# Residual grouped-query attention over a paged key-value cache with rotary embedding

A Trainium2 kernel in raw Bass, and a series of changes to it. Each change is traced through the code, then its result is given.

The kernel runs 64 units (8 key heads times 8 batch rows) as a software pipeline, with one program per engine inside `nc.Block()` and semaphores as the only ordering between them. In period i of the first loop the engines project queries and keys for unit j = i + 1, score unit i, multiply probabilities by values for unit w = i - 1 and project the output of unit o = i - 2; that loop covers periods -1 to 8 and a second loop the rest. TensorE does projections, transposes, scores and `times_v` into the PSUM tensors `S`, `T`, `O`, `Q`, `KV` and `Y`, while ScalarE and VectorE split operands into a high and a low part and perform the softmax. GpSimd gathers value rows, computes the norm scales, normalises probabilities and, in `values`, scales each value tile by a power of two that `v_exponent` derives from `v_total`. Buffers rotate by unit (`raw_v` over 3 slots, `vh` and `vl` over 2), and the reuse of these waits on a semaphore count that names an earlier unit.

## The inputs

The reference program's inputs, by name, type and shape:

~~~text
x: float32 [8, 128, 512]
itok_B_0_15: int32 [8]
itok_Bx16_0_63: int32 [8, 16]
itok_B_207_1644: int32 [8]
L0_cond_weight: float32 [16, 512, 512]
L1_cond_Wq: float32 [4096, 512]
L1_cond_Wk: float32 [1024, 512]
L1_cond_Wv: float32 [1024, 512]
L1_cond_Wo: float32 [512, 4096]
L1_cond_q_norm_w: float32 [128]
L1_cond_k_norm_w: float32 [128]
L1_cond_k_cache: float32 [64, 32, 8, 128]
L1_cond_v_cache: float32 [64, 32, 8, 128]
~~~

## The kernel

This version passes the check below. Parts that the changes do not touch are left out, as marked.

~~~python
from contextlib import ExitStack
import numpy as np
import concourse.bass as bass
from concourse import mybir
F32 = mybir.dt.float32
F32R = mybir.dt.float32r
BF16 = mybir.dt.bfloat16
F16 = mybir.dt.float16
I32 = mybir.dt.int32
ALU = mybir.AluOpType
ACT = mybir.ActivationFunctionType
P = 128
NB = 8
NK = 8
G = 4
HID = 512
D = 128
NT = 4
NPG = 16
PSZ = 32
KEYS = 640
NU = NB * NK
EPS = 1e-6
WC = 512
NWC = 10
NWH = 14
NWL = 15
N_WARM = 34
N_FILL = (5, 9)
MAGIC = 12582912.0
MASKED = 1e30
# ... lines 32 to 34 left out
HALF_PI = 1.5707963267948966
PI_IN = 3.1415925
ANG_SIN, ANG_COS = 7, 9
ROPE_DVE = 13
ROOT_D = float(np.sqrt(D))
T_BANK = (0, 1, 0, 0, 1)
NL = NB + 1
NA = 8
LAST = NU - 1
PS = 4096.0
V_UP = 204.0 * 2 ** 23
V_DOWN = 38.0 * 2 ** 23
RING = 6
COPY_SP = (0, 1, 1, 1, 1, 1, 1, 2, 0, 1, 1, 1, 1, 1)
COPY_ACT = (2, 2, 3, 2, 2, 3, 3, 2, 1, 0, 0, 0, 0, 0)
NGRP = NPG // 4
HI_ACT = {(0, 6): (0, 1), (0, 7): (1, 0), (0, 8): (1, 1), (0, 9): (1, 1),
          0: (-5, 0), 1: (-4, 0), 2: (-3, 0), 3: (-3, 1), 4: (-2, 0), 5: (-2, 1),
          6: (0, 0), 7: (0, 1), 8: (1, 0), 9: (1, 1)}
LO_DVE = {(0, 6): (1, 0), (0, 7): (1, 1), (0, 9): (2, 0), (1, 4): (-2, 1), (1, 5): (-2, 1)}
LO_POOL = {(0, 8): (1, 1), 0: (-5, 1), 1: (-4, 1), 2: (-3, 1), 3: (-2, 0), 4: (-2, 1),
           5: (-1, 0), 6: (0, 1), 7: (1, 0), 8: (1, 1), 9: (2, 0)}
LOAD_AT = {0: -6, 1: -5, 2: -4, 3: -4, 4: -3, 5: -2, 6: -1, 7: 0, 8: 0, 9: 1}
# ... lines 58 to 74 left out
def build(nc, x, xt, lw, wall, kv, ids_lens, table, pages, qkw, consts, iota, out):
    with ExitStack() as ctx:
        def sb(name, shape, dt=F32):
            return ctx.enter_context(nc.sbuf_tensor(name, shape, dt))
        def pb(name, shape, dt=F32):
            return ctx.enter_context(nc.psum_tensor(name, shape, dt))
        def sem(name):
            return ctx.enter_context(nc.semaphore(name))
        def slots(name, n):
            return [sem(f"{name}{i}") for i in range(n)]
# ... lines 85 to 118 left out
        ptl = sb("ptl", [P, 3, G * P], F16)
        oh = sb("oh", [P, G * P], F32R)
        ol = sb("ol", [P, G * P], F32R)
        ident = sb("ident", [P, P])
        ssq = sb("ssq", [P, 2, 8])
        var = sb("var", [P, 2, 8])
        rst = sb("rst", [P, 2, 8])
        mhalf = sb("mhalf", [P, 8])
        warmed = sb("warmed", [P, 8])
        kmin = sb("kmin", [P, 1])
        nb = sb("nb", [P, 2, G])
        sm = sb("sm", [P, 2, G])
        rc = sb("rc", [P, 2, G])
        il = sb("il", [P, 2 * NB], I32)
        tabb = sb("tabb", [P, NB * NT], I32)
        page = sb("page", [1, NB * NPG + NB], I32)
        cst = sb("cst", [P, 3 + 64])
        rowsb = cst[:, 0:3]
        ilf = sb("ilf", [P, 2 * NB])
# ... lines 138 to 160 left out
        def plane(a):
            return a.bitcast(F16).rearrange("p (k n) -> p k n", n=P)
# ... lines 163 to 166 left out
        def raw_v(u):
            return vraw[:, u % 3, :].rearrange("p (t d) -> p t d", t=NT + 1)
        def v_scale(u):
            return vsc[:, u % 2:u % 2 + 1].bitcast(F32)
        def v_back(u):
            return vrc[:, u % 4:u % 4 + 1].bitcast(F32)
        def plane_tile(u, which, t):
            return planes[place(u)][which].rearrange("p (g t) n -> p g t n", g=G)[:, :, t, :]
        S = pb("S", [P, 2, 512])
        T = pb("T", [P, 2, 512])
        O = pb("O", [P, 512])
        Q = pb("Q", [P, 512])
        KV = pb("KV", [P, 512])
        Y = pb("Y", [P, 512])
        v_total_at = T[:, 0, 0:1]
        d_ids, d_small, d_tab, d_page, d_iota = (sem("d_ids"), sem("d_small"), sem("d_tab"),
                                                 sem("d_page"), sem("d_iota"))
        d_w, d_xt, d_x, d_rawk, d_rawv = (slots("d_w", NWC), slots("d_xt", 2), slots("d_x", 2),
                                          slots("d_rawk", 2), slots("d_rawv", 2))
        d_lw = [slots("d_lwa", 4), slots("d_lwb", 1)]
        d_out = sem("d_out")
        d_copy = slots("d_copy", NB)
        d_k, d_v, d_mask, d_lenc, d_rows = (slots("d_k", 2), slots("d_v", 2), slots("d_mask", 2),
                                            sem("d_lenc"), sem("d_rows"))
        d_t1 = [slots("d_t1a", 2), slots("d_t1b", 2)]
        d_t2 = [slots("d_t2a", 2), slots("d_t2b", 2)]
        c_id0, c_ident, c_mhalf, c_mask_new = (sem("c_id0"), sem("c_ident"), sem("c_mhalf"),
                                               sem("c_mask_new"))
        c_ilf, c_tabf, c_kidx, c_kidx1, c_pos, c_ang, c_sin, c_cos = (
            sem("c_ilf"), sem("c_tabf"), sem("c_kidx"), sem("c_kidx1"), sem("c_pos"), sem("c_ang"), sem("c_sin"),
            sem("c_cos"))
        c_rope, c_ropep, c_ropew, c_lenc, c_rows = (sem("c_rope"), sem("c_ropep"), sem("c_ropew"),
                                                    sem("c_lenc"), sem("c_rows"))
        l_mm, l_add, l_t, l_hi, l_lo = (sem("l_mm"), sem("l_add"), sem("l_t"), sem("l_hi"),
                                        sem("l_lo"))
        w_hi, w_lo = slots("w_hi", NWC), slots("w_lo", NWC)
        p_q, p_kv, p_qt, p_kt, p_s, p_t, p_pv, p_y = (
            sem("p_q"), sem("p_kv"), sem("p_qt"), sem("p_kt"), sem("p_s"), sem("p_t"), sem("p_pv"),
            sem("p_y"))
        a_sqk, a_vn, a_sqq, a_exp, a_kc, a_kn, a_q, a_p, a_o = (
            sem("a_sqk"), sem("a_vn"), sem("a_sqq"), sem("a_exp"), sem("a_kc"), sem("a_kn"),
            sem("a_q"), sem("a_p"), sem("a_o"))
        v_max, v_rc, v_qm1, v_qm2, v_km, v_kadd = (
            sem("v_max"), sem("v_rc"), sem("v_qm1"), sem("v_qm2"), sem("v_km"), sem("v_kadd"))
        v_kn, v_q, v_p, v_o, v_y = sem("v_kn"), sem("v_q"), sem("v_p"), sem("v_o"), sem("v_y")
        g_vhi, g_vlo, g_kc, g_var, g_rst, g_norm = (
            sem("g_vhi"), sem("g_vlo"), sem("g_kc"), sem("g_var"), sem("g_rst"), sem("g_norm"))
        q_added, g_kvar0, g_krst0 = sem("q_added"), sem("g_kvar0"), sem("g_krst0")
        v_sm, a_f1, v_f2 = sem("v_sm"), sem("a_f1"), sem("v_f2")
        c_ones, a_vss, p_vt, v_exp, g_vs, g_vr, g_vm = (
            sem("c_ones"), sem("a_vss"), sem("p_vt"), sem("v_exp"), sem("g_vs"), sem("g_vr"),
            sem("g_vm"))
        a_norm, v_norm = sem("a_norm"), sem("v_norm")
        copy = nc.dram_tensor("cache_rows", (2 * NK, NB, NPG, PSZ * D), F32, kind="Internal").ap()
        mask_rows = nc.dram_tensor("mask_rows", (NB, NT * P), BF16, kind="Internal").ap()
        kt_regs = [nc.sync.alloc_register(f"page{j}") for j in range(4)]
        id_reg = nc.sync.alloc_register("id")
        copy_regs = [nc.scalar.alloc_register(f"copied{j}") for j in range(12)]
        def bc(src, n):
            return src.unsqueeze(0).broadcast_to([P, n])
        def place(u):
            return (u - NA) % 2
        def slot(u, g):
            return G * place(u) + g if u < NA else (G * (u - NA) + g) % RING
        def lower16(u, g):
            part = slice(g % 2 * (KEYS // 2), (g % 2 + 1) * (KEYS // 2))
            return pr[:, slot(u, g - g % 2), part].bitcast(F16)
        def turned_at(u, t):
            if u == LAST:
                return S[:, t - 2, :] if t in (2, 3) else T[:, t % 2, :]
            return T[:, T_BANK[t], :]
        def p_place(parts, u, t):
            if u == LAST:
                return planes[1][parts].rearrange("p k n -> p (k n)")[:, G * P * t:G * P * (t + 1)]
            return (pth, ptl)[parts][:, (5 * u + t) % 3, :]
        def turned_part(u, t):
            return 5 * (NA if u == LAST else u) + t
        def last_o(half):
            return Q[:, 0:256] if half == 0 else S[:, 0, 256:512]
        def last_y(half):
            return KV[:, 0:256] if half == 0 else O[:, 256:512]
        def raw_at(u):
            return u % 2
        def taken(u):
            return 16 * ((u - NA) // 2 + 1)
# ... lines 252 to 277 left out
        def l0_in(b):
            if b == 3:
                return xts3, lws3
            return (xts1, lws1) if b == 1 else (xts, lws)
        def l0_bank(b):
            return Y[:, :] if b <= 3 else KV[:, :]
        def wh_cols(hk, c):
            n = (NWC * hk + c) % NWH
            return slice(n * WC, (n + 1) * WC)
        def wl_cols(hk, c):
            n = (NWC * hk + c) % NWL
            return slice(n * WC, (n + 1) * WC)
        def w_raw(hk, c):
            return wraw[:, wl_cols(hk, c)]
# ... lines 292 to 301 left out
        def x_cols(b):
            return slice(b * P, (b + 1) * P)
        def halves(a):
            return a.rearrange("p (h f) -> p h f", h=2)
        block = ctx.enter_context(nc.Block())
        @block.sync
        def _(e):
# ... lines 309 to 374 left out
            def store(w):
                e.wait_ge(v_y, w + 1)
                e.dma_start(out[w % NB], acc[:, w % NB, :]).then_inc(d_out, 16)
            def next_weights(i):
                for hk, c in at_period(LOAD_AT, i):
                    load_w(hk, c)
            def load_mask(u):
                if u >= 2:
                    e.wait_ge(v_max, 4 * (u - 1))
                e.dma_start(mask[:, u % 2, 0:NT * P], bc(mask_rows[u % NB], NT * P)
                            ).then_inc(d_mask[u % 2], 16)
# ... lines 386 to 434 left out
            for half in range(2):
                e.wait_ge(v_y, NU + half)
                e.dma_start(out[NB - 1, :, 256 * half:256 * half + 256],
                            acc[:, NB - 1, 256 * half:256 * half + 256]).then_inc(d_out, 16)
            e.wait_ge(d_out, 16 * (NB + 1))
        @block.gpsimd
        def _(e):
            def gather_v(v, t):
                hk, b = divmod(v, NB)
                if t == 0:
                    e.wait_ge(c_kidx, 1)
                    if hk == 1:
                        e.wait_ge(c_kidx1, 1)
                    if v >= 3:
                        e.wait_ge(g_vlo, v - 2)
                rows_of = (kidx, kidx1)[hk]
                e.indirect_dma_start(
                    out=raw_v(v)[:, t, :], out_offset=None,
                    in_=kv.rearrange("c a (r d) -> (c a r) d", d=D),
                    in_offset=bass.IndirectOffsetOnAxis(
                        ap=rows_of[:, NT * b + t:NT * b + t + 1], axis=0)
                ).then_inc(d_rawv[v % 2], 16)
            def minus(dst, src, hi):
                return e.tensor_tensor(dst, src, hi.bitcast(F32), ALU.subtract)
            def split_w(period, place):
                for hk, c in at_period(LO_POOL, period, place):
                    e.wait_ge(w_hi[c], hk + 1)
                    minus(wl[:, wl_cols(hk, c)], w_raw(hk, c), wh[:, wh_cols(hk, c)]
                          ).then_inc(w_lo[c], 1)
            def norm(u, g):
                e.wait_ge(v_rc, 2 * u + (2 if g == 3 else 1))
                e.tensor_scalar(pr[:, slot(u, g), :], pr[:, slot(u, g), :], rc[:, u % 2, g:g + 1],
                                1.0, ALU.mult, ALU.mult).then_inc(g_norm, 1)
            def values(u):
                e.wait_ge(v_exp, u + 1)
                e.tensor_scalar(vsc[:, u % 2:u % 2 + 1], vexp[:, u % 2:u % 2 + 1], -1.0, V_UP,
                                ALU.mult, ALU.add).then_inc(g_vs, 1)
                e.tensor_scalar(vrc[:, u % 4:u % 4 + 1], vexp[:, u % 2:u % 2 + 1], 1.0, V_DOWN,
                                ALU.mult, ALU.add).then_inc(g_vr, 1)
                e.wait_ge(g_vs, u + 1)
                e.tensor_scalar(raw_v(u), raw_v(u), v_scale(u), 1.0, ALU.mult, ALU.mult
                                ).then_inc(g_vm, 1)
                if u >= 2:
                    e.wait_ge(p_pv, 5 * (u - 1))
                e.wait_ge(g_vm, u + 1)
                e.tensor_scalar(vh[:, u % 2, :, :], raw_v(u), 1.0, 1.0, ALU.mult, ALU.mult
                                ).then_inc(g_vhi, 1)
                e.wait_ge(g_vhi, u + 1)
                e.tensor_tensor(vl[:, u % 2, :, :], raw_v(u), vh[:, u % 2, :, :], ALU.subtract
                                ).then_inc(g_vlo, 1)
            def keys_lo(j):
                e.wait_ge(a_kc, j + 1)
                if j >= 2:
                    e.wait_ge(p_s, 4 * (j - 1))
                minus(kl[:, j % 2, 0:512], rawk[raw_at(j)], kh[:, j % 2, 0:512]).then_inc(g_kc, 1)
            def q_sum(j):
                e.wait_ge(v_qm2, j + 1)
                e.tensor_tensor(m1[:, :, :], m1[:, :, :], m2[:, :, :], ALU.add).then_inc(q_added, 1)
            def first_key_scale():
                s = slice(G, G + 1)
                e.wait_ge(a_sqk, 1)
                e.tensor_scalar(var[:, 0, s], ssq[:, 0, s], 1.0, D * EPS, ALU.mult, ALU.add
                                ).then_inc(g_kvar0, 1)
                e.wait_ge(g_kvar0, 1)
                e.tensor_tensor(rst[:, 0, s], var[:, 0, s], mhalf[:, s], ALU.pow
                                ).then_inc(g_krst0, 1)
            def scales(j):
                s = slice(0, G + 1 if j else G)
                e.wait_ge(a_sqk, j + 1)
                e.wait_ge(a_sqq, j + 1)
                e.tensor_scalar(var[:, j % 2, s], ssq[:, j % 2, s], 1.0, D * EPS, ALU.mult, ALU.add
                                ).then_inc(g_var, 1)
                e.wait_ge(g_var, j + 1)
                e.tensor_tensor(rst[:, j % 2, s], var[:, j % 2, s], mhalf[:, s], ALU.pow
                                ).then_inc(g_rst, 1)
            def rope_part(n, part):
                src = sn if part < 2 else cs
                wt, scale = ((qw_s, -1.0), (kw_s, ROOT_D))[n]
                half = slice(64 * (part % 2), 64 * (part % 2) + 64)
                dst = tab[:, 2:NB, 2 * n + (part < 2), half]
                wv = wt[:, half].unsqueeze(1).broadcast_to([P, NB - 2, 64])
                e.wait_ge(c_sin if part < 2 else c_cos, 1)
                e.wait_ge(d_small, 16)
                e.tensor_tensor(dst, src[:, 2:NB, :], wv, ALU.mult).then_inc(c_ropew, 1)
                e.wait_ge(c_ropew, {0: 1, 2: 2, 3: 3}[part])
                e.tensor_scalar(dst, dst, -scale if part == 1 else scale, 1.0, ALU.mult,
                                ALU.mult).then_inc(c_ropep, 1)
            e.memset(ident[:, :], 0.0).then_inc(c_id0, 1)
            e.wait_ge(c_id0, 1)
# ... lines 524 to 526 left out
            e.memset(ones[:, :], 1.0).then_inc(c_ones, 1)
            e.memset(mask[:, :, NT * P:KEYS], 0.0).then_inc(c_mask_new, 1)
            e.wait_ge(c_mhalf, 1)
            for t in range(NT):
                gather_v(0, t)
            for t in range(2):
                gather_v(1, t)
            for i in range(-1, NA + 1):
                j = i + 1
                if i > 0:
                    values(i - 1)
                if 1 < j < NL:
                    gather_v(j, 0)
                    gather_v(j, 1)
                split_w(i, 0)
                if i == -1:
                    first_key_scale()
                else:
                    q_sum(j)
                scales(j)
                keys_lo(j)
                if i == -1:
                    gather_v(1, 2)
                    gather_v(1, 3)
                if 1 < j < NL:
                    gather_v(j, 2)
                    gather_v(j, 3)
                if 0 <= i < NA:
                    for g in range(3):
                        norm(i, g)
                split_w(i, 1)
                if i == -1:
                    rope_part(0, 0)
                    rope_part(0, 2)
                    rope_part(0, 3)
                if 0 <= i < NA:
                    norm(i, 3)
            for i in range(NA + 1, NU + 1):
                j, w = i + 1, i - 1
                nxt = j < NU
                split_w(i, 0)
                if nxt:
                    keys_lo(j)
                    q_sum(j)
                if nxt:
                    scales(j)
                values(w)
                split_w(i, 1)
        @block.scalar
        def _(e):
            def rounded(dst, src):
                return e.activation(dst, src, ACT.Copy)
            def split_chunk(hk, c):
                e.wait_ge(d_w[c], 16 * (hk + 1))
                wait_products(e, NWC * hk + c - NWH)
                rounded(wh[:, wh_cols(hk, c)], w_raw(hk, c)).then_inc(w_hi[c], 1)
            def split_w(period, place):
                for hk, c in at_period(HI_ACT, period, place):
                    split_chunk(hk, c)
# ... lines 586 to 602 left out
            def last_output_hi(half):
                e.wait_ge(p_pv, 5 * LAST + 1 + half)
                if half == 0:
                    e.wait_ge(p_y, 4 * LAST)
                    e.wait_ge(g_vr, NU)
                part = slice(256 * half, 256 * half + 256)
                e.activation(oh[:, part], last_o(half), ACT.Copy, scale=v_back(LAST)
# ... lines 610 to 618 left out
            def q_squares(j):
                e.wait_ge(v_qm2, j + 1)
                for r in range(G):
                    part = Q[:, r * D:(r + 1) * D]
# ... lines 623 to 652 left out
            def upper_plane(u, g):
                n = u - NA
                e.wait_ge(v_rc, 2 * (NA + n) + g // 2 + 1)
                if n > 0:
                    e.wait_ge(d_t1[(u - 1) % 2][g // 2], taken(u - 1))
# ... lines 658 to 660 left out
            def norm_last(g):
                e.wait_ge(v_rc, 2 * LAST + 1)
                e.activation(pr[:, slot(LAST, g), :], pr[:, slot(LAST, g), :], ACT.Copy,
                             scale=rc[:, LAST % 2, g:g + 1]).then_inc(a_norm, 1)
# ... lines 665 to 669 left out
            def new_k_hi(j):
                e.wait_ge(p_kt, j + 1)
                rounded(kh[:, j % 2, 512:640], KV[:, 256:384]).then_inc(a_kn, 1)
            def exp(u, g):
                e.wait_ge(v_max, 4 * u + g + 1)
                e.activation(pr[:, slot(u, g), :], pr[:, slot(u, g), :], ACT.Exp,
                             bias=nb[:, u % 2, g:g + 1], scale=-1.0,
                             accum_out=sm[:, u % 2, g:g + 1]).then_inc(a_exp, 1)
# ... lines 678 to 814 left out
        def _(e):
            def minus(dst, src, hi):
                return e.tensor_tensor(dst, src, hi.bitcast(F32), ALU.subtract)
            def less_scaled(dst, src, scale, hi):
                return e.scalar_tensor_tensor(out=dst, in0=src, scalar=scale, in1=hi.bitcast(F32),
                                              op0=ALU.mult, op1=ALU.subtract)
# ... lines 821 to 824 left out
            def split_w(period, place):
                for hk, c in at_period(LO_DVE, period, place):
                    split_chunk(hk, c)
            def rope_part(n, part, rest):
                src = sn if part < 2 else cs
                wt, scale = ((qw_s, -1.0), (kw_s, ROOT_D))[n]
                half = slice(64 * (part % 2), 64 * (part % 2) + 64)
                bs = slice(2, NB) if rest else slice(0, 2)
                e.wait_ge(c_sin if part < 2 else c_cos, 1)
                e.wait_ge(d_small, 16)
                e.scalar_tensor_tensor(
                    out=tab[:, bs, 2 * n + (part < 2), half], in0=src[:, bs, :],
                    scalar=-scale if part == 1 else scale,
                    in1=wt[:, half].unsqueeze(1).broadcast_to([P, NB - 2 if rest else 2, 64]),
                    op0=ALU.mult, op1=ALU.mult).then_inc(c_rope, 1)
            def l0_add(b):
                e.wait_ge(l_mm, b + 1)
                e.wait_ge(d_x[b % 2], 16 * (b // 2 + 1))
                e.tensor_tensor(acc[:, b, :], acc[:, b, :], l0_bank(b), ALU.add
                                ).then_inc(l_add, 1)
# ... lines 845 to 854 left out
            def key_rows_1():
                e.tensor_scalar(kidx1, tabf[:, 0:NT * (NL - NB)], 32.0, rowsb[:, 2:3], ALU.mult, ALU.add
                                ).then_inc(c_kidx1, 1)
            def largest(u, g):
                if g == 0:
                    if u == 0:
                        e.wait_ge(c_mask_new, 1)
                    e.wait_ge(d_mask[u % 2], 16 * (u // 2 + 1))
                    e.wait_ge(g_rst, u + 1)
                h = G * (u - NA) + g - RING
                if h >= 0:
                    if h % 2 == 0:
                        e.wait_ge(d_t2[(NA + h // G) % 2][h % G // 2], taken(NA + h // G))
                    else:
                        e.wait_ge(v_f2, h + 1)
                elif u > NA:
                    e.wait_ge(p_t, 5 * NA)
                elif u >= 2 and g == 0:
                    e.wait_ge(p_t, 5 * (u - 1))
                elif u == 1 and g == 0:
                    e.wait_ge(l_mm, 2)
                elif g == 0:
                    e.wait_ge(c_cos, 1)
                e.wait_ge(p_s, 4 * u + g + 1)
                e.tensor_tensor_reduce(
                    pr[:, slot(u, g), :].rearrange("p (a n) -> p a n", a=2), S[:, :, 0:320],
                    mask[:, u % 2, :].rearrange("p (a n) -> p a n", a=2), rst[:, u % 2, g:g + 1], 3e38,
                    ALU.add, ALU.min, nb[:, u % 2, g:g + 1]).then_inc(v_max, 1)
            def recip(u, gs):
                e.wait_ge(a_exp, 4 * u + gs.stop)
                e.reciprocal(rc[:, u % 2, gs], sm[:, u % 2, gs]).then_inc(v_rc, 1)
            def scaled_recip(u, half):
                gs = slice(2 * half, 2 * half + 2)
                e.wait_ge(a_exp, 4 * u + gs.stop)
                e.tensor_scalar(sm[:, u % 2, gs], sm[:, u % 2, gs], 1.0 / PS, None,
                                ALU.mult).then_inc(v_sm, 1)
                e.wait_ge(v_sm, 2 * (u - NA) + half + 1)
                e.reciprocal(rc[:, u % 2, gs], sm[:, u % 2, gs]).then_inc(v_rc, 1)
            def norm_last(g):
                e.wait_ge(v_rc, 2 * LAST + 2)
                e.tensor_scalar(pr[:, slot(LAST, g), :], pr[:, slot(LAST, g), :],
                                rc[:, LAST % 2, g:g + 1], None, ALU.mult).then_inc(v_norm, 1)
            def lower_plane(u, g):
                e.wait_ge(a_f1, G * (u - NA) + g + 1)
                if g % 2:
                    e.wait_ge(v_f2, G * (u - NA) + g)
                e.scalar_tensor_tensor(
                    out=lower16(u, g), in0=pr[:, slot(u, g), :], scalar=rc[:, u % 2, g:g + 1],
                    in1=upper16[:, g, :], op0=ALU.mult, op1=ALU.subtract).then_inc(v_f2, 1)
            def p_lo(u, t):
                e.wait_ge(a_p, turned_part(u, t) + 1)
                e.scalar_tensor_tensor(out=p_place(1, u, t), in0=turned_at(u, t), scalar=PS,
                                       in1=p_place(0, u, t), op0=ALU.mult, op1=ALU.subtract
                                       ).then_inc(v_p, 1)
            def v_exponent(u):
                e.wait_ge(p_vt, u + 1)
                if u >= 2:
                    e.wait_ge(g_vr, u - 1)
                e.tensor_scalar(vexp[:, u % 2:u % 2 + 1], v_total_at.bitcast(I32), 24, 23,
                                ALU.logical_shift_right, ALU.logical_shift_left).then_inc(v_exp, 1)
            def q_part(v, which):
                return tab[:, v % NB, which, :].unsqueeze(1).broadcast_to([P, G, D])
            def output_lo(o):
                e.wait_ge(a_o, o + 1)
                less_scaled(ol[:, :], O[:, :], v_back(o), oh[:, :]).then_inc(v_o, 1)
            def last_output_lo(half):
                e.wait_ge(a_o, NU + half)
                part = slice(256 * half, 256 * half + 256)
                less_scaled(ol[:, part], last_o(half), v_back(LAST), oh[:, part]).then_inc(v_o, 1)
# ... lines 924 to 928 left out
            def q_products(j):
# ... lines 930 to 936 left out
                e.tensor_tensor(m1[:, :, :], Q[:, :].rearrange("p (r d) -> p r d", r=G),
                                q_part(j, 0), ALU.mult).then_inc(v_qm1, 1)
                if j >= 1:
                    e.wait_ge(q_added, j)
                e.tensor_tensor(m2[:, :, :].rearrange("p r (h f) -> p r h f", h=2)[:, :, ::-1, :],
                                Q[:, :].rearrange("p (r h f) -> p r h f", r=G, h=2),
                                q_part(j, 1).rearrange("p r (h f) -> p r h f", h=2), ALU.mult
                                ).then_inc(v_qm2, 1)
            def first_q_sum():
                e.wait_ge(v_qm2, 1)
                e.tensor_tensor(m1[:, :, :], m1[:, :, :], m2[:, :, :], ALU.add).then_inc(q_added, 1)
            def k_products(j):
                e.wait_ge(a_vn, j + 1)
                if j >= 1:
                    e.wait_ge(p_kt, j)
                if j == 0:
                    e.wait_ge(c_rope, 8)
                e.tensor_tensor(k1[:, :], KV[:, 0:128], tab[:, j % NB, 2, :], ALU.mult)
                e.tensor_tensor(halves(k2[:, :])[:, ::-1, :], halves(KV[:, 0:128]),
                                halves(tab[:, j % NB, 3, :]), ALU.mult).then_inc(v_km, 1)
            def k_sum(j):
                if j:
                    e.wait_ge(g_rst, j + 1)
                else:
                    e.wait_ge(g_krst0, 1)
                e.wait_ge(v_km, j + 1)
                e.tensor_tensor_reduce(k1[:, :], k1[:, :], k2[:, :], rst[:, j % 2, 4:5], 3e38,
                                       ALU.add, ALU.min, kmin[:, :]).then_inc(v_kadd, 1)
            def q_lo(j):
                e.wait_ge(a_q, j + 1)
                minus(ql[:, j % 2, :], T[:, 1, :], qh[:, j % 2, :]).then_inc(v_q, 1)
            def new_k_lo(j):
                e.wait_ge(a_kn, j + 1)
                minus(kl[:, j % 2, 512:640], KV[:, 256:384], kh[:, j % 2, 512:640]
                      ).then_inc(v_kn, 1)
            def add_output(o):
                e.wait_ge(p_y, 4 * o + 4)
                if o < NB:
                    e.wait_ge(l_t, o + 1)
                e.tensor_tensor(acc[:, o % NB, :], acc[:, o % NB, :], Y[:, :], ALU.add
                                ).then_inc(v_y, 1)
# ... lines 978 to 981 left out
            e.tensor_scalar(mask[0:NB, 1, 0:NT * P], iot[:, :], lencf[:, 0:1], MASKED, ALU.is_ge,
                            ALU.mult).then_inc(c_rows, 1)
            e.wait_ge(d_ids, 32)
            e.tensor_copy(ilf[:, :], il[:, :]).then_inc(c_ilf, 1)
            e.wait_ge(c_ilf, 1)
            e.tensor_scalar(posf[:, :], lenf, rowsb[:, 0:1], None, ALU.add).then_inc(c_pos, 1)
            e.wait_ge(c_pos, 1)
            for b in range(NB):
# ... lines 990 to 994 left out
            e.wait_ge(c_ang, 2)
            e.tensor_scalar(rnd, rnd, -MAGIC, None, ALU.add).then_inc(c_ang, 1)
            for i, c in enumerate((TWO_PI_1, TWO_PI_2, TWO_PI_3)):
                e.wait_ge(c_ang, 3 + i)
                e.scalar_tensor_tensor(out=ang, in0=rnd, scalar=-c, in1=ang, op0=ALU.mult,
                                       op1=ALU.add).then_inc(c_ang, 1)
            e.wait_ge(c_ang, 6)
            e.tensor_scalar(ang, ang, PI_IN, -PI_IN, ALU.min, ALU.max).then_inc(c_ang, 1)
            e.wait_ge(c_ang, ANG_SIN)
            e.scalar_tensor_tensor(out=rnd, in0=ang, scalar=-1.0, in1=ang, op0=ALU.mult,
                                   op1=ALU.max).then_inc(c_ang, 1)
            e.wait_ge(c_ang, 8)
            e.tensor_scalar(rnd, rnd, -1.0, HALF_PI, ALU.mult, ALU.add).then_inc(c_ang, 1)
            key_rows()
            for part in range(2):
# ... lines 1010 to 1016 left out
            for part in range(2, 4):
                rope_part(0, part, 0)
            for i in range(-1, NA + 1):
                j, w, o, lb = i + 1, i - 1, i - 2, i + 2
                turn = w >= 0
                if i == 2:
                    key_rows_1()
                if o >= 0:
                    output_lo(o)
                if turn:
                    v_exponent(w)
                if i >= 0:
                    largest(i, 0)
                if i == 0:
                    l0_lo(1)
                q_products(j)
                if i == -1:
                    first_q_sum()
                    for part in range(4):
                        rope_part(1, part, 0)
                if turn:
                    p_lo(w, 0)
                if i >= 0:
# ... lines 1040 to 1046 left out
                        rope_part(1, part, 1)
                if i == NA:
                    scaled_recip(i, 0)
                if lb == 2:
                    l0_add(lb)
                if i >= 0:
                    largest(i, 2)
                if turn:
                    p_lo(w, 2)
                k_sum(j)
                q_lo(j)
                if 0 <= i < NA:
                    recip(i, slice(0, 3))
                if 2 < lb < NB:
                    l0_add(lb)
                if i >= 0:
                    largest(i, 3)
                if i == NA:
                    lower_plane(i, 0)
                if turn:
                    p_lo(w, 3)
                    p_lo(w, 4)
                new_k_lo(j)
                if i == -1:
                    l0_add(1)
                    rope_part(0, 1, 1)
# ... lines 1073 to 1078 left out
                if 0 <= i < NA:
                    recip(i, slice(3, 4))
                elif i == NA:
                    lower_plane(i, 1)
                    scaled_recip(i, 1)
                if o >= 0:
                    add_output(o)
            for i in range(NA + 1, NU + 2):
                j, w, o = i + 1, i - 1, i - 2
                real, nxt = i < NU, j < NU
                if w == NA:
                    v_exponent(w)
                if real:
                    largest(i, 0)
                if w < LAST:
                    lower_plane(w, 2)
                if nxt:
                    q_products(j)
                if i == LAST:
                    largest(i, 1)
                if w < LAST:
# ... lines 1100 to 1109 left out
                split_w(i, 0)
                if nxt:
                    k_products(j)
                if i < LAST:
                    scaled_recip(i, 0)
                elif i == LAST:
                    recip(i, slice(0, 2))
                if real:
                    largest(i, 2)
                if nxt:
                    k_sum(j)
                if i < LAST:
                    lower_plane(i, 0)
                if nxt:
                    q_lo(j)
                if real:
                    v_exponent(i)
                    largest(i, 3)
                if nxt:
                    new_k_lo(j)
                split_w(i, 1)
# ... lines 1131 to 1147 left out
        def _(e):
# ... lines 1149 to 1152 left out
            def four_turned(dst, tiles):
                for i, tile in enumerate(tiles):
                    made = e.transpose(dst[:, i * P:(i + 1) * P], tile, ident[:, :])
                return made
            def l0_part(b, t):
                xs, ws = l0_in(b)
                if t == 0:
                    e.wait_ge(d_xt[b % 2], 16 * (b // 2 + 1))
                    if b >= 4:
                        e.wait_ge(v_km, b)
                        e.wait_ge(a_vn, b)
                    elif b >= 1:
                        e.wait_ge(l_add, b)
                if b == 0 or t == 0:
                    e.wait_ge(d_lw[b % 2][t], 16 * (b // 2 + 1))
                made = e.matmul(l0_bank(b), xs[:, t, :], ws[:, t, :], start=(t == 0), stop=(t == 3))
                if t == 3:
                    made.then_inc(l_mm, 1)
            def l0_product(b):
                for t in range(4):
                    l0_part(b, t)
# ... lines 1174 to 1204 left out
            def scores(u, g):
# ... lines 1206 to 1214 left out
                if u or g:
                    e.wait_ge(v_max, 4 * u + g)
                part(qh, kh, True, False)
                if g == 0:
                    e.wait_ge(g_kc, u + 1)
                    e.wait_ge(v_kn, u + 1)
                part(qh, kl, False, False)
                if g == 0:
                    e.wait_ge(v_q, u + 1)
                part(ql, kh, False, True).then_inc(p_s, 1)
            def turn_p(u, t):
                if t == 0:
                    e.wait_ge(g_norm, 4 * u + 4)
                    e.wait_ge(v_exp, u + 1)
                if t < 2 and u >= 1:
                    e.wait_ge(v_p, 5 * (u - 1) + 4 + t)
                elif t in (2, 3):
                    e.wait_ge(v_p, 5 * u + t if t == 3 else 5 * u + 1)
                elif t == 4:
                    e.wait_ge(v_q, u + 3)
                four_turned(T[:, T_BANK[t], :], [pr[:, slot(u, g), t * P:(t + 1) * P]
                                                 for g in range(G)]).then_inc(p_t, 1)
            def turn_last(t):
# ... lines 1238 to 1240 left out
                elif t == 1:
                    e.wait_ge(v_q, NU)
                elif t == 2:
                    e.wait_ge(v_max, 4 * NU)
                elif t == 4:
                    e.wait_ge(v_p, 5 * NA + 1)
                four_turned(turned_at(LAST, t),
                            [pr[:, slot(LAST, g), t * P:(t + 1) * P] for g in range(G)]
                            ).then_inc(p_t, 1)
            def v_total(u):
                if u == 0:
                    e.wait_ge(c_ones, 1)
                e.wait_ge(a_vss, u + 1)
                if 1 <= u <= NA:
                    e.wait_ge(v_p, 5 * u - 1)
                elif u > NA:
                    e.wait_ge(v_exp, u)
                e.matmul(v_total_at, ones[:, :], vss[:, u % 2:u % 2 + 1], start=True, stop=True
                         ).then_inc(p_vt, 1)
            def times_v(u, t):
                if t == 0:
                    e.wait_ge(g_vlo, u + 1)
                    if u >= 1:
                        e.wait_ge(v_o, u)
                    if u >= NA:
                        for pair in range(2):
                            e.wait_ge(d_t1[u % 2][pair], taken(u))
                            e.wait_ge(d_t2[u % 2][pair], taken(u))
                if u < NA:
                    e.wait_ge(v_p, 5 * u + t + 1)
                    ph, pl = p_place(0, u, t), p_place(1, u, t)
                else:
                    ph, pl = plane_tile(u, 0, t), plane_tile(u, 1, t)
                three(O[:, :], vh[:, u % 2, t, :], vl[:, u % 2, t, :], ph, pl, t == 0, t == NT
                      ).then_inc(p_pv, 1)
            def last_times_v(t, half):
                u, part = LAST, slice(256 * half, 256 * half + 256)
                if t == 0 and half == 0:
                    e.wait_ge(g_vlo, NU)
                    e.wait_ge(a_sqq, NU)
                if half == 0:
                    e.wait_ge(v_p, turned_part(u, t) + 1)
                made = three(last_o(half), vh[:, u % 2, t, :], vl[:, u % 2, t, :],
                             p_place(0, u, t)[:, part], p_place(1, u, t)[:, part], t == 0, t == NT)
                if t == NT:
                    made.then_inc(p_pv, 1)
            def last_project(r, half):
                if r == 0 and half == 0:
                    e.wait_ge(v_kn, NU)
                if r in (0, 2) and half == 0:
                    e.wait_ge(v_o, NU + r // 2)
                hi = wh_cols(NK - 1, 6 + r).start + 256 * half
                lo = wl_cols(NK - 1, 6 + r).start + 256 * half
# ... lines 1294 to 1297 left out
            def project_o(u, r):
                hk = u // NB
                if r == 0:
                    e.wait_ge(v_o, u + 1)
                    if u >= 1:
                        e.wait_ge(v_y, u)
                    elif NB > 3:
                        e.wait_ge(l_add, 4)
                if u % NB == 0:
                    e.wait_ge(w_lo[6 + r], hk + 1)
                three(Y[:, :], oh[:, r * P:(r + 1) * P], ol[:, r * P:(r + 1) * P],
                      wh[:, wh_cols(hk, 6 + r)], wl[:, wl_cols(hk, 6 + r)], r == 0, r == 3
                      ).then_inc(p_y, 1)
            def turn_q(v):
                e.wait_ge(q_added, v + 1)
                if v > NA + 1:
                    e.wait_ge(v_q, v)
                    if v == NA + 2:
                        e.wait_ge(v_p, 5 * NA)
                elif v >= 2:
                    e.wait_ge(v_p, 5 * (v - 2) + 2)
                four_turned(T[:, 1, :], [m1[:, r, :] for r in range(G)]).then_inc(p_qt, 1)
            def turn_k(v):
                e.wait_ge(v_kadd, v + 1)
                if 3 <= v < NB - 1:
                    e.wait_ge(l_add, v + 2)
                e.transpose(KV[:, 256:384], k1[:, :], ident[:, :]).then_inc(p_kt, 1)
            e.wait_ge(c_ident, 1)
            def keep_busy(n):
                for _ in range(n):
                    e.transpose(T[:, 1, 0:P], ident[:, :], ident[:, :])
            keep_busy(N_WARM)
            l0_product(0)
# ... lines 1331 to 1333 left out
            for i in range(-1, NA + 1):
# ... lines 1335 to 1348 left out
                if lb == 2:
                    l0_product(2)
                if turn:
                    times_v(w, 0)
                if last:
                    project_o(o, 0)
                if i >= 0:
                    scores(i, 2)
                if turn:
                    turn_p(w, 2)
                turn_q(j)
                if lb == 1:
                    l0_part(1, 0)
                    turn_k(j)
                    for t in range(1, 4):
                        l0_part(1, t)
                elif lb == 2:
                    l0_turn(2)
                if turn:
                    times_v(w, 1)
                if last:
# ... lines 1370 to 1379 left out
                if 2 < lb < NB:
                    l0_turn(lb)
                if turn:
                    times_v(w, 2)
                if last:
                    project_o(o, 2)
                if turn:
                    times_v(w, 3)
                if last:
                    project_o(o, 3)
                if turn:
                    times_v(w, 4)
                if i >= 0:
                    v_total(i)
            for i in range(NA + 1, NU):
                j, w, o = i + 1, i - 1, i - 2
                nxt = j < NU
                scores(i, 0)
                if nxt:
                    project_q(j)
                    scores(i, 1)
                if o >= NA:
                    times_v(o, 3)
# ... lines 1403 to 1442 left out
def kernel(x, itok_B_0_15, itok_Bx16_0_63, itok_B_207_1644, L0_cond_weight, L1_cond_Wq, L1_cond_Wk,
# ... lines 1444 to 1450 left out
    def by_head(w, n):
        return w.reshape(NK, n, 4, P).transpose(0, 3, 2, 1)
# ... lines 1453 to 1481 left out
    for name, a in arrays.items():
        ins[f"in_{name}"] = a
        args.append(nc.dram_tensor(f"in_{name}", a.shape, mybir.dt.from_np(a.dtype),
                                   kind="ExternalInput").ap())
    o = nc.dram_tensor("out_0", (NB, P, HID), F32, kind="ExternalOutput").ap()
# ... lines 1487 to 1490 left out
~~~

## The check

Each version is built for the chip and then run in the instruction-level simulator with its race detector on. The run must end, and the outputs must be finite and agree with the reference within bounds. A version can fail by a data race (a PSUM bank conflict among them), a semaphore race, a deadlock, NaN or inf, wrong values, a read of memory that it has not written, or a refusal by the build. The simulator fills memory that was never written with NaN and refuses most reads of bytes that still belong to an earlier tile.

## Change 1, to the kernel above

~~~diff
--- before.py
+++ after.py
@@ -206,11 +206,12 @@
         a_sqk, a_vn, a_sqq, a_exp, a_kc, a_kn, a_q, a_p, a_o = (
             sem("a_sqk"), sem("a_vn"), sem("a_sqq"), sem("a_exp"), sem("a_kc"), sem("a_kn"),
             sem("a_q"), sem("a_p"), sem("a_o"))
-        v_max, v_rc, v_qm1, v_qm2, v_km, v_kadd = (
-            sem("v_max"), sem("v_rc"), sem("v_qm1"), sem("v_qm2"), sem("v_km"), sem("v_kadd"))
+        v_max, v_rc, v_qm1, v_qm2, v_km, g_kadd = (
+            sem("v_max"), sem("v_rc"), sem("v_qm1"), sem("v_qm2"), sem("v_km"), sem("g_kadd"))
         v_kn, v_q, v_p, v_o, v_y = sem("v_kn"), sem("v_q"), sem("v_p"), sem("v_o"), sem("v_y")
         g_vhi, g_vlo, g_kc, g_var, g_rst, g_norm = (
             sem("g_vhi"), sem("g_vlo"), sem("g_kc"), sem("g_var"), sem("g_rst"), sem("g_norm"))
+        g_kraw = sem("g_kraw")
         q_added, g_kvar0, g_krst0 = sem("q_added"), sem("g_kvar0"), sem("g_krst0")
         v_sm, a_f1, v_f2 = sem("v_sm"), sem("a_f1"), sem("v_f2")
         c_ones, a_vss, p_vt, v_exp, g_vs, g_vr, g_vm = (
@@ -507,6 +508,16 @@
                 e.wait_ge(g_var, j + 1)
                 e.tensor_tensor(rst[:, j % 2, s], var[:, j % 2, s], mhalf[:, s], ALU.pow
                                 ).then_inc(g_rst, 1)
+            def k_sum(j):
+                e.wait_ge(v_km, j + 1)
+                e.tensor_tensor(k1[:, :], k1[:, :], k2[:, :], ALU.add).then_inc(g_kraw, 1)
+                if j:
+                    e.wait_ge(g_rst, j + 1)
+                else:
+                    e.wait_ge(g_krst0, 1)
+                e.wait_ge(g_kraw, j + 1)
+                e.tensor_scalar(k1[:, :], k1[:, :], rst[:, j % 2, 4:5], 1.0, ALU.mult, ALU.mult
+                                ).then_inc(g_kadd, 1)
             def rope_part(n, part):
                 src = sn if part < 2 else cs
                 wt, scale = ((qw_s, -1.0), (kw_s, ROOT_D))[n]
@@ -541,9 +552,12 @@
                 split_w(i, 0)
                 if i == -1:
                     first_key_scale()
+                    k_sum(j)
                 else:
                     q_sum(j)
                 scales(j)
+                if i >= 0:
+                    k_sum(j)
                 keys_lo(j)
                 if i == -1:
                     gather_v(1, 2)
@@ -564,13 +578,14 @@
             for i in range(NA + 1, NU + 1):
                 j, w = i + 1, i - 1
                 nxt = j < NU
+                values(w)
+                if nxt:
+                    keys_lo(j)
                 split_w(i, 0)
                 if nxt:
-                    keys_lo(j)
                     q_sum(j)
-                if nxt:
                     scales(j)
-                values(w)
+                    k_sum(j)
                 split_w(i, 1)
         @block.scalar
         def _(e):
@@ -954,14 +969,6 @@
                 e.tensor_tensor(k1[:, :], KV[:, 0:128], tab[:, j % NB, 2, :], ALU.mult)
                 e.tensor_tensor(halves(k2[:, :])[:, ::-1, :], halves(KV[:, 0:128]),
                                 halves(tab[:, j % NB, 3, :]), ALU.mult).then_inc(v_km, 1)
-            def k_sum(j):
-                if j:
-                    e.wait_ge(g_rst, j + 1)
-                else:
-                    e.wait_ge(g_krst0, 1)
-                e.wait_ge(v_km, j + 1)
-                e.tensor_tensor_reduce(k1[:, :], k1[:, :], k2[:, :], rst[:, j % 2, 4:5], 3e38,
-                                       ALU.add, ALU.min, kmin[:, :]).then_inc(v_kadd, 1)
             def q_lo(j):
                 e.wait_ge(a_q, j + 1)
                 minus(ql[:, j % 2, :], T[:, 1, :], qh[:, j % 2, :]).then_inc(v_q, 1)
@@ -1053,7 +1060,6 @@
                     largest(i, 2)
                 if turn:
                     p_lo(w, 2)
-                k_sum(j)
                 q_lo(j)
                 if 0 <= i < NA:
                     recip(i, slice(0, 3))
@@ -1116,8 +1122,6 @@
                     recip(i, slice(0, 2))
                 if real:
                     largest(i, 2)
-                if nxt:
-                    k_sum(j)
                 if i < LAST:
                     lower_plane(i, 0)
                 if nxt:
@@ -1318,7 +1322,7 @@
                     e.wait_ge(v_p, 5 * (v - 2) + 2)
                 four_turned(T[:, 1, :], [m1[:, r, :] for r in range(G)]).then_inc(p_qt, 1)
             def turn_k(v):
-                e.wait_ge(v_kadd, v + 1)
+                e.wait_ge(g_kadd, v + 1)
                 if 3 <= v < NB - 1:
                     e.wait_ge(l_add, v + 2)
                 e.transpose(KV[:, 256:384], k1[:, :], ident[:, :]).then_inc(p_kt, 1)
~~~

This moves `k_sum` from VectorE to GpSimd as an add and a scale, replacing `v_kadd` with `g_kadd`, adding `g_kraw`, and reordering Pool's second loop. Two things are to be checked: whether every wait in Pool's new order is met without work that Pool issues later, and whether `k_sum` reads `k1` and `k2` only after both writes of `k_products` have landed.

In Pool's second loop `values(w)`, w = i - 1, waits for `v_exp` i and for `p_pv` 5(i - 2), the products up to unit i - 3. VectorE runs `v_exponent(8)` at the head of period 9 and each later one in its own period, one ahead of Pool's use. `keys_lo(j)` waits for `p_s` 4i, the scores up to unit i - 1, which need `k_sum(i - 1)` from Pool's period i - 2. `k_sum(j)` follows `scales(j)`, its source of `g_rst` j + 1, and `k_products(j)` needs `p_kt` j, hence no `k_sum` after `k_sum(j - 1)`. At i = -1, `first_key_scale` raises `g_krst0` just before. Ten calls in the first loop and 54 in the second (j = 10 to 63) give `turn_k` its 64 counts of `g_kadd`. No wait points forward.

`k_products` writes `k1`, then `k2`, with `v_km` attached to the second. The Trainium skill's PSUM page gives VectorE a strict FIFO queue and attached increments on completion, so one count covers both writes. The scale waits for `g_kraw` j + 1. The next `k_products` waits for `p_kt`, after `turn_k` has read `k1`, so neither buffer is rewritten early.

Verdict: it passes the check.

Result: the version passed the check.

## Change 2, to the kernel above

~~~diff
--- before.py
+++ after.py
@@ -1251,9 +1251,7 @@
                 if u == 0:
                     e.wait_ge(c_ones, 1)
                 e.wait_ge(a_vss, u + 1)
-                if 1 <= u <= NA:
-                    e.wait_ge(v_p, 5 * u - 1)
-                elif u > NA:
+                if u >= 1:
                     e.wait_ge(v_exp, u)
                 e.matmul(v_total_at, ones[:, :], vss[:, u % 2:u % 2 + 1], start=True, stop=True
                          ).then_inc(p_vt, 1)
~~~

This replaces the wait of `v_total` on `v_p` for units 1 to `NA` with the wait on `v_exp` that later units use. Two things are to be checked: whether every read of `T` bank 0 by `p_lo` is over before `v_total` writes `v_total_at`, and whether `v_exp` reaches `u` without work that TensorE issues after `v_total(u)`.

`times_v(w, 4)` stands directly before `v_total(i)` in TensorE's first loop, with w = i - 1. For units below `NA` it executes `e.wait_ge(v_p, 5 * u + t + 1)`, here 5(i - 1) + 5 = 5i. The removed count was 5i - 1, for i = 1 to 8. By `T_BANK = (0, 1, 0, 0, 1)` parts 0, 2 and 3 use bank 0, and 5i covers all five `p_lo` of unit w. The Trainium skill's TensorE page has matmuls start and complete in program order, so `v_total_at` is written after those reads. Another VectorE read of the bank, `v_exponent(u - 1)`, is the one that the new wait counts.

VectorE issues `v_exponent(w)` near the head of period i, and `p_lo(w, 0)` to `p_lo(w, 4)` behind it in one FIFO queue. `v_p` 5i therefore implies `v_exp` i, which is u. `v_exponent(u - 1)` itself waits for `p_vt` u, raised by `v_total(u - 1)` one period earlier. The new wait is already satisfied when TensorE reaches it, and units above 8 keep the wait they had.

Verdict: it passes the check.

Result: the version passed the check.

## Change 3, to the kernel above

~~~diff
--- before.py
+++ after.py
@@ -178,7 +178,7 @@
         Q = pb("Q", [P, 512])
         KV = pb("KV", [P, 512])
         Y = pb("Y", [P, 512])
-        v_total_at = T[:, 0, 0:1]
+        v_total_at = S[:, 0, 320:321]
         d_ids, d_small, d_tab, d_page, d_iota = (sem("d_ids"), sem("d_small"), sem("d_tab"),
                                                  sem("d_page"), sem("d_iota"))
         d_w, d_xt, d_x, d_rawk, d_rawv = (slots("d_w", NWC), slots("d_xt", 2), slots("d_x", 2),
~~~

This moves `v_total_at` from column 0 of `T` bank 0 to column 320 of `S` bank 0, with all waits unchanged. Two things are to be checked: whether the read by `v_exponent` is ordered against the next writes of `scores` to that bank, and whether the matmul of `v_total` is ordered against the reads of `S` by `largest`.

`S` is two banks of 512 fp32 columns, so column 320 of `S[:, 0, :]` shares its 2 KiB bank with the score columns 0 to 319. `v_exponent(0)` reads it at the head of VectorE's period 1. The wait of `scores(1, 0)` on `v_max` 4 counts `largest(0, 3)`, which stands ahead of `v_exponent(0)`, so that count does not cover the read.

TensorE's first loop body ends with `v_total(i)`. The second loop opens with `scores(9, 0)`, which needs `v_max` 36, so `scores(i, 3)` must stand in the body, ahead of `v_total(i)`. For u = 0 `v_total` waits only for `c_ones` 1 and `a_vss` 1. `largest(0, 3)` waits for `p_s` 4, raised by `scores(0, 3)` ahead of `v_total(0)`, and reads `S[:, :, 0:320]`.

Neither waits for the other. For u = 1 to 8 `v_p` 5u - 1 puts `v_total` behind `largest(u, 3)`; unit 0 has no such wait. This pair lies in period 0 and is met before the first one. The Trainium skill's PSUM page makes it a collision even at disjoint columns, with wrong data for the reader.

Verdict: it fails with a data race.

Result: the version failed with a data race.

~~~text
PsumBankConflict: PSUM bank conflict (core 0): DVE READ(S) and the earlier PE WRITE(S) both use PSUM bank 0, partitions 0-31, and nothing orders them: the earlier instruction is PE instruction #155 and engine DVE is only synchronized with PE instructions through #153. Two engines may not access one 2048-byte PSUM bank within the same 32-partition quadrant at the same time, reads included and whether or not their bytes overlap (here partitions 0-127 on PE and 0-127 on DVE): the bank is one single-ported RAM per partition and the hardware does not arbitrate. On trn2 the NEFF runs to completion and NRT reports TRAINIUM_NC_ERROR_TYPE_PSUM_COLLISION (NRT_EXEC_COMPLETED_WITH_ERR, code 1004), a colliding read can return corrupted data and a colliding Activation or DVE write is mostly dropped; measured for every pairing of a PE write, an Activation read or write and a DVE read or write in one block, clean across quadrants and across banks. Order the two with a semaphore wait, or put them on different banks. (neuron-cc's scheduler fences such pairs, in a pass concourse does not run; Tile serializes the accesses to each PSUM bank.)
[cut]
~~~
